# A change to a kernel

A Trainium2 kernel in raw Bass. Each change is traced through the code before it is run; then its result is given, and at the end why.

## The inputs

From the reference program:

~~~python
kernel_name = 'mk_recurrent_d1_jaxref_r4_d57f1f'
~~~

The reference program's inputs, by name, type and shape:

~~~text
L0_attn_hidden_states: float32 [1, 2048, 512]
L0_attn_W_qkv: float32 [512, 4096]
L0_attn_W_z: float32 [512, 2048]
L0_attn_W_b: float32 [512, 16]
L0_attn_W_a: float32 [512, 16]
L0_attn_conv_w: float32 [4096, 4]
L0_attn_dt_bias: float32 [16]
L0_attn_A_log: float32 [16]
L0_attn_norm_weight: float32 [128]
L0_attn_W_out: float32 [2048, 512]
L0_ffn_gate_w: float32 [8, 512]
L0_ffn_w1: float32 [8, 512, 2048]
L0_ffn_b1: float32 [8, 2048]
L0_ffn_w2: float32 [8, 2048, 512]
L0_ffn_b2: float32 [8, 512]
~~~

## The kernel

This version passes the check below. Parts that the changes do not touch are left out, as marked.

~~~python
from contextlib import ExitStack
import concourse.bass as bass
import numpy as np
from concourse import mybir
P = 128
T, D = 2048, 512
KEY_HEADS, HEADS, HD = 8, 16, 128
KW = 4
EXPERTS, DFF, TOP = 8, 2048, 2
LN_EPS, L2_EPS, RMS_EPS = 1e-5, 1e-6, 1e-6
NT = T // P
ND = D // P
SB = 512
NSB = T // SB
CPS = SB // P
REP = HEADS // KEY_HEADS
NCH = CPS * REP
NAB = 2 * HEADS + EXPERTS
SERIES = 9
B32 = 32
NQD = P // B32
NPROB = NQD * NCH
KQ_LIFE = 4
SPLIT = P // NPROB
VM = B32 // SPLIT
# ... lines 26 to 33 left out
TPX = NT // XPARTS
FP = 8
FW = DFF // FP
# ... lines 37 to 44 left out
def constants():
    i = np.arange(P)
    begin = np.zeros((P, VM, B32))
# ... lines 48 to 50 left out
    parts = {
# ... lines 52 to 57 left out
        "begin": begin.reshape(P, VM * B32),
    }
    at, where = 0, {}
# ... lines 61 to 68 left out
rows_out eg0 eg1 dec0 dec1 begin0 begin1 a_out a_in v_out vt_in v_x kq_x
xT smallT ab_turned sums score_parts scores_sum rows_turned
proj_k proj_q proj_v0 proj_v1 z_proj pair_kq keys queries solved state_add out_add lev_y32 lev_z32 lev_y64 lev_z64
sw_hi xn_hi ab_T ab_in exp_steps exp_sum rows
tap_k tap_q tap_v0 tap_v1 act_k act_q act_v0 act_v1 carry z_gate q_sq k_rem v_tok U squares y32 z32 y64 inv w_hi
softplus_steps router_steps stats var shift xn xn_lo beta softplus router rows_zero
conv_k conv_q conv_v0 conv_v1 nk nk_eps nk_beta c_neg c_rem q_eps CP E k_turned q_turned v_turned V_diag S_zero R S ms og w_lo_kq
half_pow rstd sw_lo k_len qd factor product solve_step w_lo_vz
up_hi gelu ffn_hi gate_tanh wo_hi ogT_hi
h_lo acc0 acc gate wo_scaled ogT_lo gated og_swap
ffn_lo wo_lo out_sum
up down s_sum
""".split()
def build(nc, x, small_w, group_w, conv_w, dt_bias, a_log, norm_w, w_out, w1, b1, w2, b2, const, where, og_dram, out):
    f32, f32r, u32 = mybir.dt.float32, mybir.dt.float32r, mybir.dt.uint32
    ALU, ACT, AX = mybir.AluOpType, mybir.ActivationFunctionType, mybir.AxisListType
    MUL, ADD, SUB = ALU.mult, ALU.add, ALU.subtract
    top = ExitStack()
    with top:
        S_ = {n: top.enter_context(nc.semaphore(n)) for n in SEMAPHORES}
        def alloc(ctx, name, free, dtype=f32, side="left"):
            return ctx.enter_context(nc.sbuf_tensor(name, [P, *free], dtype, side=side))
        bank = [top.enter_context(nc.psum_tensor(f"bank{i}", [P, 512], f32)) for i in range(8)]
        eg_dram = nc.dram_tensor("eg_dram", (NT, HEADS, P), f32, kind="Internal").ap()
# ... lines 93 to 98 stand in the diff
        C = {n: cst[:, a:b] for n, (a, b) in where.items() if b <= kept}
        xn_life = ExitStack()
        xn_hi = alloc(xn_life, "xn_hi", [ND, T], f32r, side="right")
        xn_lo = alloc(xn_life, "xn_lo", [ND, T], f32r, side="right")
        rw = alloc(top, "rw", [TOP, NT])
        expert = alloc(top, "expert", [8], u32)
        bias1 = alloc(top, "bias1", [TOP, DFF // P])
        att = ExitStack()
        w_hi, w_lo, cvx = {}, {}, {}
        w_raw = alloc(att, "w_raw", [2, ND, P])
        for k in ("k", "q"):
            w_hi[k] = alloc(att, f"w_hi_{k}", [ND, P], f32r)
        for k in ("k", "q"):
            w_lo[k] = alloc(att, f"w_lo_{k}", [ND, P], f32r)
        w_hi["v0"], w_lo["v0"] = (alloc(att, f"w_{n}_v0", [ND, P], f32r) for n in ("hi", "lo"))
        E = alloc(att, "E", [CPS, REP * P])
        w_hi["v1"], w_lo["v1"] = (alloc(att, f"w_{n}_v1", [ND, P], f32r) for n in ("hi", "lo"))
        alloc(att, "gap_z", [16])
        w_hi["z"], w_lo["z"] = (alloc(att, f"w_{n}_z", [ND, REP * HD], f32r) for n in ("hi", "lo"))
        for k in ORDER:
            cvx[k] = alloc(att, f"cvx_{k}", [SB + KW - 1])
# ... lines 120 to 122 left out
        vS = alloc(att, "vS", [REP, SB])
# ... lines 124 to 128 left out
        kqT = alloc(att, "kqT", [KQ_LIFE, CPS, 2, P])
# ... lines 130 to 147 left out
        ab_T = alloc(p1, "ab_T", [SB])
# ... lines 149 to 152 left out
        ab = alloc(p1, "ab", [NT, NAB])
        score_part = alloc(p1, "score_part", [EXPERTS])
        scores = alloc(p1, "scores", [EXPERTS])
        best = alloc(p1, "best", [8])
        expert_f = alloc(p1, "expert_f", [8])
        pick = alloc(p1, "pick", [TOP, EXPERTS])
        picked = alloc(p1, "picked", [NT, EXPERTS])
        lmax = alloc(p1, "lmax", [NT])
        lsum = alloc(p1, "lsum", [NT])
        beta = alloc(p1, "beta", [NT, HEADS])
        g = alloc(p1, "g", [NT, HEADS])
        eg = alloc(p1, "eg", [NT, HEADS])
        p1.close()
        p2b = ExitStack()
        A_in = alloc(p2b, "A_in", [B32 * B32])
        V = alloc(p2b, "V", [2, VM, B32])
        prod = alloc(p2b, "prod", [VM, B32])
        alloc(p2b, "gap", [40])
# ... lines 171 to 178 stand in the diff
        R = alloc(p2b, "R", [REP, HD])
        U = alloc(p2b, "U", [2, REP, HD])
        k_rem.append(alloc(p2b, "k_rem1", [CPS, REP, HD]))
        og = alloc(p2b, "og", [2, REP, HD])
        squares = alloc(p2b, "squares", [REP, HD])
        S = alloc(p2b, "S", [REP, HD])
        v_tok = alloc(p2b, "v_tok", [REP, CPS, HD])
        decb = alloc(p2b, "decb", [2, REP * P])
        p2b.close()
        p2.close()
        att.close()
        p3 = ExitStack()
        raw = alloc(p3, "ffn_raw", [2, ND * FW])
        fw = {(n, h, 0): alloc(p3, f"ffn_w{n}_{h}0", [ND * FW], f32r) for n in (1, 2) for h in ("hi", "lo")}
        p3.close()
        x_res = alloc(top, "x_res", [2, D])
        y_out = alloc(top, "y_out", [2, D])
        wo_hi2 = alloc(top, "wo_hi2", [HEADS // WO, D], f32r)
        wo_lo2 = alloc(top, "wo_lo2", [HEADS // WO, D], f32r)
        hid = alloc(top, "hid", [2, SB])
        h_hi = alloc(top, "h_hi", [2, NF, SB], f32r)
        h_lo = alloc(top, "h_lo", [2, NF, SB], f32r)
# ... lines 201 to 233 left out
        def toks(sb):
            return slice(sb * SB, (sb + 1) * SB)
# ... lines 236 to 247 left out
        def tiles(p):
            return slice(CPS * p, CPS * (p + 1))
        def gate_cols(p):
            return slice(CPS * HEADS * p, CPS * HEADS * (p + 1))
        def gate_bank(n):
            width = CPS * HEADS
            return bank[7][:, 256 + n * width:256 + (n + 1) * width]
        def twice(a, n=REP):
            return a.rearrange("p (o t) -> p o t", o=1).to_broadcast([P, n, P])
        def Cn(b, ch):
            return CP[:, b % 2, ch, :]
        def PT(b, ch):
            return CP[:, 2 + b % 3, ch, :]
        def CnPT(b, ch):
            lo, hi = b % 2, 2 + b % 3
            return CP[:, lo:hi + 1:hi - lo, ch, :]
        def quads(t, q, at, n):
            return t[q * B32:(q + 1) * B32, :, at:at + n]
        def psum_heads(ps, n):
            return ps.rearrange("p (c t) -> p c t", c=NCH)
        def w_kq(gr, kind):
            return 2 * gr + ("k", "q").index(kind) + 1
        def w_vz(gr, kind):
            return 4 * gr + {"v0": 1, "v1": 2, "z": 4}[kind]
# ... lines 272 to 278 stand in the diff
            return 4 * p + 2
        def exp_y(p):
            return 4 * p + 3
        def exp_b(p):
            return 4 * p + 4
        def exp_g(p):
            return 4 * p + 5
        def split3(pe, ps, lh, ll, rh, rl, first, last):
            pe.matmul(ps, lh, rh, start=first, stop=False)
            pe.matmul(ps, lh, rl, start=False, stop=False)
            return pe.matmul(ps, ll, rh, start=False, stop=last)
        def tensor(pe):
            def turn_x(t):
                if t >= 3:
                    pe.wait_ge(S_["xn_lo"], t - 2)
                pe.wait_ge(S_["xn"], t + 1)
                for k in range(ND):
                    i = pe.transpose(turn_bank(t)[:, k * P:(k + 1) * P], x_in[:, t, k * P:(k + 1) * P], C["ident"])
                i.then_inc(S_["xT"], 1)
            def small(sb):
# ... lines 299 to 303 left out
                elif sb == 3:
# ... lines 305 to 322 left out
            def turn_rates(p):
# ... lines 324 to 327 left out
                elif p:
                    pe.wait_ge(S_["ab_T"], p + 2 if p == 1 else NSB)
                for n, src in enumerate((eg, decay)):
                    flat = src[:, :, :].rearrange("p t h -> p (t h)")
                    i = pe.transpose(bank[6][0:CPS * HEADS, n * P:(n + 1) * P], flat[:, gate_cols(p)], C["ident"])
                i.then_inc(S_["rows_turned"], 1)
# ... lines 334 to 337 left out
            def project(b, kind):
                gr, sb = b // NSB, b % NSB
                if kind in "kq":
# ... lines 341 to 347 left out
            def project_k(st):
                if is_block(st - 1):
                    pe.wait_ge(S_["z_gate"], CPS * (st - 1) + 1)
                elif st == 0:
                    pe.wait_ge(S_["conv_k"], CONV)
                project(st + 1, "k")
            def project_q(st):
                if is_block(st - 1):
                    pe.wait_ge(S_["z_gate"], CPS * (st - 1) + 2)
                elif st == 0:
# ... lines 358 to 371 left out
            def project_z(st, c):
# ... lines 373 to 377 left out
                elif c == 1:
                    pe.wait_ge(S_["conv_v1"], CONV * st)
                elif c == 2 and is_block(st + 1):
                    pe.wait_ge(S_["conv_k"], CONV * (st + 2))
                elif c == 2:
                    pe.wait_ge(S_["z_gate"], CPS * b + 1)
                elif is_block(st + 1):
# ... lines 385 to 387 left out
                t = slice(sb * SB + c * P, sb * SB + (c + 1) * P)
# ... lines 389 to 391 left out
            def pair_matrices(st, half):
# ... lines 393 to 397 left out
                elif half == 1:
                    pe.wait_ge(S_["CP"], CPS * st + 2)
                for i in range(2):
                    c = 2 * half + i
                    r = pe.matmul(KQ_BANK[half][:, i * 2 * P:(i + 1) * 2 * P], kqT[:, b % KQ_LIFE, c, 0, :], kqT[:, b % KQ_LIFE, c, :, :].rearrange("p a t -> p (a t)"), start=True, stop=True)
                r.then_inc(S_["pair_kq"], 1)
            def join_y32(b):
# ... lines 405 to 407 left out
                for ch in range(NCH):
                    at = slice(ch * B32, (ch + 1) * B32)
# ... lines 410 to 412 left out
            def join_z32(b):
                pe.wait_ge(S_["y32"], b + 1)
                for ch in range(NCH):
                    at = slice(NCH * B32 + ch * B32, NCH * B32 + (ch + 1) * B32)
# ... lines 417 to 430 left out
            def chain_keys(b, i):
# ... lines 432 to 435 left out
                elif n == 2:
# ... lines 437 to 442 left out
                pe.matmul(bank[K_BANK][:, 0:REP * HD], kqT[:, b % KQ_LIFE, i, 0, :], Sf, start=True, stop=True).then_inc(S_["keys"], 1)
# ... lines 444 to 446 left out
                elif p >= 2:
                    pe.wait_ge(S_["og"], p - 1)
                for h in range(REP):
                    at = slice((REP * (n % 2) + h) * HD, (REP * (n % 2) + h + 1) * HD)
# ... lines 451 to 460 left out
            def chain_state(b, i):
                n = CPS * b + i
                if i == 0:
                    pe.wait_ge(S_["k_rem"], b + 1)
                pe.wait_ge(S_["U"], n + 1)
                for h in range(REP):
                    r = pe.matmul(bank[K_BANK][:, h * HD:(h + 1) * HD], k_rem[b % 2][:, i, h, :], U[:, n % 2, h, :], start=True, stop=True)
                r.then_inc(S_["state_add"], 1)
            def chain_out(b, i):
# ... lines 470 to 473 left out
                for h in range(REP):
                    at = slice((REP * (n % 2) + h) * HD, (REP * (n % 2) + h + 1) * HD)
                    r = pe.matmul(bank[O_BANK[p % 2]][:, at], PT(b, REP * i + h), U[:, n % 2, h, :], start=False, stop=h == REP - 1)
                r.then_inc(S_["out_add"], 1)
            def attention_step(st):
                ahead, now, turned, chain = is_block(st + 1), is_block(st), is_block(st - 1), is_block(st - 2)
# ... lines 480 to 483 left out
                if turned:
# ... lines 485 to 487 left out
                if now:
# ... lines 489 to 492 left out
                if turned:
# ... lines 494 to 500 left out
                if turned:
# ... lines 502 to 511 left out
                if turned:
# ... lines 513 to 518 left out
                if now:
                    project_v0(st)
                if turned:
# ... lines 522 to 524 left out
                if turned:
# ... lines 526 to 532 left out
                if turned:
                    join_y64(st - 1)
            def up_part(i, k):
                n, sb = BLOCKS[i // NF]
                ft = i % NF
                fs = slice(ft * P, (ft + 1) * P)
# ... lines 539 to 542 left out
                elif k == 0 and i == 2:
                    pe.wait_ge(S_["CP"], CPS * NU)
                elif k == 0 and i >= 4:
# ... lines 546 to 565 left out
            def down(j):
                n, sb = BLOCKS[j]
                hb = j % 2
                for c in range(CPS):
                    i = j * CPS + c
                    ts = slice(c * P, (c + 1) * P)
# ... lines 572 to 651 left out
            for j in range(NBLK):
                if j == 0:
                    up(1, first=1)
                elif j + 1 < NBLK:
# ... lines 656 to 659 left out
        def scalar(act):
            def turned_x(t):
                src = turn_bank(t)[:, :].rearrange("p (k c) -> p k c", k=ND)
                act.wait_ge(S_["xT"], t + 1)
                act.copy(xn_hi[:, :, t * P:(t + 1) * P], src).then_inc(S_["xn_hi"], 1)
# ... lines 665 to 689 left out
            def rates(p):
                low, at = slice(0, CPS * HEADS), 2 * (p % 2)
# ... lines 692 to 694 left out
                act.wait_ge(S_["rows_turned"], p + 1)
                if p >= 2:
                    act.wait_ge(S_["rows_out"], 32 * (p - 1))
# ... lines 698 to 706 left out
            def split_weights(n):
# ... lines 708 to 711 left out
                elif gr:
# ... lines 713 to 715 left out
            def tap(b, kind):
                nonlocal carries
                carries += 1
                gr, sb = b // NSB, b % NSB
                n = ORDER.index(kind)
                cv = cvx[kind]
                if sb == 0:
                    if b:
                        act.wait_ge(S_[f"act_{kind}"], b)
                    act.copy(cv[:, 0:KW - 1], C["zero"][:, 0:KW - 1]).then_inc(S_["carry"], 1)
                else:
                    act.wait_ge(S_[f"act_{kind}"], b)
                    act.copy(cv[:, 0:KW - 1], cv[:, SB:SB + KW - 1]).then_inc(S_["carry"], 1)
                act.wait_ge(S_[f"proj_{kind}"], b + 1)
                act.wait_ge(S_["carry"], carries)
                act.mul(cv[:, KW - 1:], P_BANK[kind][:, :], taps[:, 4 * gr + n, 0:1]).then_inc(S_[f"tap_{kind}"], 1)
            def silu(b, kind):
                act.wait_ge(S_[f"conv_{kind}"], CONV * (b + 1))
# ... lines 734 to 740 stand in the diff
                            act.wait_ge(S_["qd"], CPS * (b - KQ_LIFE + 1))
                    dst = kqT[:, b % KQ_LIFE, :, "kq".index(kind), :]
# ... lines 743 to 749 stand in the diff
                b = st - 1
                act.wait_ge(S_["z_proj"], CPS * b + c + 1)
                if b >= 2:
                    act.wait_ge(S_["og"], 2 * (b - 2) + c // 2 + 1)
                act.activation(z_gate[:, b % 2, c, :], Z_BANK[c][:, 0:REP * HD], ACT.Silu).then_inc(S_["z_gate"], 1)
# ... lines 755 to 761 stand in the diff
                b = st - 1
                act.wait_ge(S_["k_turned"], b + 1)
                act.wait_ge(S_["c_rem"], b + 1)
                for c in range(CPS):
                    for h in (1, 0):
                        i = act.mul(k_rem[b % 2][:, c, h, :], k_rem[b % 2][:, c, 0, :], c_rem[:, b % 4, c, h:h + 1])
                i.then_inc(S_["k_rem"], 1)
            def put_v(st, half):
                b = st - 1
                act.wait_ge(S_["v_turned"], b + 1)
                if b >= 2:
                    act.wait_ge(S_["factor"], 2 * (b - 2) + 1)
                else:
                    act.wait_ge(S_["k_len"], b + 1)
                for i in range(2):
                    c = 2 * half + i
                    r = act.mul(v_tok[:, :, c, :], v_tok[:, :, c, :], roots[:, b % 4, c:c + 1])
                r.then_inc(S_["v_tok"], 1)
            def put_y32(b):
# ... lines 781 to 783 left out
                act.copy(Y32[32:64, :, :], bank[LA][32:64, 0:NCH * B32].rearrange("p (c t) -> p c t", c=NCH))
                act.copy(Y32[96:128, :, :], bank[LB][96:128, 0:NCH * B32].rearrange("p (c t) -> p c t", c=NCH)).then_inc(S_["y32"], 1)
            def put_z32(b):
                act.wait_ge(S_["lev_z32"], b + 1)
                at = slice(NCH * B32, 2 * NCH * B32)
                act.copy(VY64[32:64, :, 0:32], bank[LA][32:64, at].rearrange("p (c t) -> p c t", c=NCH))
                act.copy(VT[0:32, b % 2, :, 32:64], bank[LA][0:32, at].rearrange("p (c t) -> p c t", c=NCH))
                act.copy(VT[64:96, b % 2, :, 96:128], bank[LB][64:96, at].rearrange("p (c t) -> p c t", c=NCH)).then_inc(S_["z32"], 1)
            def put_y64(b):
                act.wait_ge(S_["lev_y64"], b + 1)
                if b:
                    act.wait_ge(S_["lev_z64"], b)
                act.copy(VY64[64:128, :, :], bank[LA][64:128, :].rearrange("p (c t) -> p c t", c=NCH)).then_inc(S_["y64"], 1)
            def put_z64(b):
                act.wait_ge(S_["lev_z64"], b + 1)
                act.copy(VT[0:64, b % 2, :, 64:128], bank[LB][0:64, :].rearrange("p (c t) -> p c t", c=NCH)).then_inc(S_["inv"], 1)
            def chain_U(b, i):
                n = CPS * b + i
# ... lines 802 to 809 stand in the diff
                p = n // 2
                act.wait_ge(S_["out_add"], n + 1)
                if p >= 2 and i % 2 == 0:
                    act.wait_ge(S_["og"], p - 1)
                if n:
                    act.wait_ge(S_["squares"], n)
                for h in range(REP):
                    at = (REP * (n % 2) + h) * HD
                    r = act.activation(squares[:, h, :], bank[O_BANK[p % 2]][:, at:at + HD], ACT.Square, accum_out=ms[:, p % 2, REP * (n % 2) + h:REP * (n % 2) + h + 1])
                r.then_inc(S_["squares"], 1)
            def store_blocks(b, quads):
                act.wait_ge(S_["CP"], CPS * (b + 1))
                if b >= 2:
                    act.wait_ge(S_["a_in"], 16 * (b - 1))
                for q in quads:
                    r = slice(q * B32, (q + 1) * B32)
                    dst = a_dram[b % 2, q * NCH:(q + 1) * NCH, :, :].rearrange("c s t -> s c t")
# ... lines 827 to 833 left out
            def attention_step(st):
                ahead, now, turned, chain = is_block(st + 1), is_block(st), is_block(st - 1), is_block(st - 2)
# ... lines 836 to 838 left out
                if turned:
# ... lines 840 to 842 left out
                if turned:
# ... lines 844 to 846 left out
                if now and st and st % NSB == 0:
                    for n in range(2, 4):
                        split_weights(group * len(PARTS) + n)
                if turned:
                    put_z(st, 0)
                if now:
                    store_blocks(st, (2, 3))
                if turned:
# ... lines 855 to 857 left out
                if turned:
# ... lines 859 to 863 left out
                if turned:
# ... lines 865 to 875 left out
                if turned:
# ... lines 877 to 879 left out
                if turned:
# ... lines 881 to 888 left out
                if now and st % NSB == 2 and group + 1 < KEY_HEADS:
                    for n in range(2):
                        split_weights((group + 1) * len(PARTS) + n)
                if turned:
# ... lines 893 to 895 left out
                if now:
                    tap(st, "v0")
                if turned:
                    put_z(st, 3)
                if now and st and st % NSB == 0:
                    for n in range(4, len(PARTS)):
                        split_weights(group * len(PARTS) + n)
                if turned:
# ... lines 904 to 906 left out
                if turned:
# ... lines 908 to 946 left out
            def split_out(m):
# ... lines 948 to 950 left out
                elif m == 3:
# ... lines 952 to 1065 left out
        def vector(dve):
            def stats_of(q):
# ... lines 1068 to 1073 left out
                r = slice(q * TPX, (q + 1) * TPX)
# ... lines 1075 to 1078 left out
            def shifts(q):
                r = slice(q * TPX, (q + 1) * TPX)
                dve.wait_ge(S_["rstd"], q + 1)
                dve.scalar_tensor_tensor(shift[:, r], moments[:, r, 0], -1.0, rstd[:, r], MUL, MUL).then_inc(S_["shift"], 1)
            def low_part(t):
                dst = slice(t * P, (t + 1) * P)
# ... lines 1085 to 1140 left out
            def convolve(b, kind):
# ... lines 1142 to 1145 left out
                for j in range(1, KW):
                    if j > 1:
                        dve.wait_ge(S_[f"conv_{kind}"], CONV * b + j - 1)
                    at = slice(KW - 1 - j, KW - 1 - j + SB)
# ... lines 1150 to 1153 left out
            def key_norms(st, half):
                b, bb = st, st % 4
                gr, sb = b // NSB, b % NSB
                r2 = slice(2 * half, 2 * half + 2)
                cg, h0 = slice(sb * CPS + 2 * half, sb * CPS + 2 * half + 2), REP * gr
# ... lines 1159 to 1165 left out
                if b >= 4 and half == 0:
                    dve.wait_ge(S_["v_tok"], 2 * (b - 4) + 2)
                    dve.wait_ge(S_["k_rem"], b - 3)
# ... lines 1169 to 1179 left out
            def key_remains(st):
                b, bb = st, st % 4
                cg, h0 = slice(b % NSB * CPS, (b % NSB + 1) * CPS), REP * (b // NSB)
# ... lines 1183 to 1186 left out
                half, i = c // 2, c % 2
                dve.wait_ge(S_["E"], CPS * b + c + 1)
                if b >= 3 and c == 0:
                    dve.wait_ge(S_["out_add"], CPS * (b - 2))
                ps = KQ_BANK[half][:, i * 2 * P:(i + 1) * 2 * P].rearrange("p (a t) -> p a t", a=2)
                for h in range(REP):
                    r = dve.scalar_tensor_tensor(CnPT(b, REP * c + h), ps, c_neg[:, bb, c, h:h + 1], twice(E[:, c, h * P:(h + 1) * P], 2), MUL, MUL)
                r.then_inc(S_["CP"], 1)
            def query_norms(b):
                bb = b % 4
                dve.wait_ge(S_["q_sq"], b + 1)
                dve.tensor_scalar(q_sq[:, bb, :], q_sq[:, bb, :], L2_EPS, RMS_EPS * HD, ADD, MUL).then_inc(S_["q_eps"], 1)
            def diagonal(b):
                dve.wait_ge(S_["vt_in"], 64 * (b + 1))
                if b:
                    dve.wait_ge(S_["lev_y64"], b)
                for q, dst in ((0, VY64[0:32, :, 0:32]), (1, VY64[32:64, :, 32:64]), (2, Y32[64:96, :, :])):
# ... lines 1204 to 1224 stand in the diff
                cols = slice(part * P, (part + 1) * P)
                dve.wait_ge(S_["w_hi"], n + 1)
                i = dve.tensor_tensor(w_lo[kind][:, :, cols], w_raw[:, n % 2, :, :], w_hi[kind][:, :, cols].bitcast(f32), SUB)
                i.then_inc(S_["w_lo_kq" if kind in "kq" else "w_lo_vz"], 1)
            def chain_R(b, i):
                n = CPS * b + i
                cg, h0 = b % NSB * CPS + i, REP * (b // NSB)
                dve.wait_ge(S_["keys"], n + 1)
                if i % 2 == 0:
                    dve.wait_ge(S_["v_tok"], 2 * b + i // 2 + 1)
                if n:
                    dve.wait_ge(S_["solved"], n)
                for h in range(REP):
                    r = dve.scalar_tensor_tensor(R[:, h, :], bank[K_BANK][:, h * HD:(h + 1) * HD], decay[:, cg, h0 + h:h0 + h + 1],
                                                 v_tok[:, h, i, :], MUL, SUB)
                r.then_inc(S_["R"], 1)
            def decayed_query(n):
                b, i = n // CPS, n % CPS
                dve.wait_ge(S_[f"dec{n % 2}"], 16 * (n // 2 + 1))
                dve.wait_ge(S_["act_q"], b + 1)
                if n >= 2:
                    dve.wait_ge(S_["queries"], n - 1)
                dve.tensor_tensor(qd[:, n % 2, :, :], twice(kqT[:, b % KQ_LIFE, i, 1, :]), decb[:, n % 2, :].rearrange("p (h t) -> p h t", h=REP), MUL).then_inc(S_["qd"], 1)
            def zero_state(b):
# ... lines 1249 to 1256 stand in the diff
                cg, h0 = b % NSB * CPS + i, REP * (b // NSB)
                dve.wait_ge(S_["state_add"], n + 1)
                for h in range(REP):
                    r = dve.scalar_tensor_tensor(S[:, h, :], S[:, h, :], total[:, cg, h0 + h:h0 + h + 1], bank[K_BANK][:, h * HD:(h + 1) * HD], MUL, ADD)
                r.then_inc(S_["S"], 1)
                if i == CPS - 1 and (b + 1) % NSB == 0 and b + 1 < NU:
                    zero_state(b + 1)
            def variance(p):
                b, half = p // 2, p % 2
                m3 = ms[:, half, :].rearrange("p (c h) -> p c h", c=2)
                dst = norms[:, (b + 2) % 4, CPS:2 * CPS].rearrange("p (c h) -> p c h", c=2) if half == 0 else m3
                qe = q_sq[:, b % 4, 2 * half:2 * half + 2].rearrange("p (c o) -> p c o", o=1).to_broadcast([P, 2, REP])
                dve.wait_ge(S_["squares"], 2 * p + 2)
                dve.wait_ge(S_["q_eps"], b + 1)
                dve.scalar_tensor_tensor(dst, m3, 1.0 / HD, qe, MUL, ADD).then_inc(S_["ms"], 1)
            def gated(p):
                b, half = p // 2, p % 2
                scale = roots[:, (b + 2) % 4, CPS:2 * CPS] if half == 0 else ms[:, half, :]
                dve.wait_ge(S_["factor"], p + 1)
                dve.wait_ge(S_["z_gate"], CPS * b + 2 * half + 2)
                if p:
                    dve.wait_ge(S_[f"og_out{(p - 1) % 2}"], 16 * ((p - 1) // 2 + 1))
                else:
                    dve.wait_ge(S_["router"], 2)
                for i in range(2):
                    for h in range(REP):
                        at = (REP * i + h) * HD
                        r = dve.scalar_tensor_tensor(og[:, i, h, :], bank[O_BANK[p % 2]][:, at:at + HD], scale[:, REP * i + h:REP * i + h + 1],
                                                     z_gate[:, b % 2, 2 * half + i, h * HD:(h + 1) * HD], MUL, MUL)
                r.then_inc(S_["og"], 1)
            def attention_step(st):
                ahead, now, turned, chain, gone = is_block(st + 1), is_block(st), is_block(st - 1), is_block(st - 2), is_block(st - 3)
                def next_query(i):
                    n = CPS * (st - 2) + i + 1
                    if 0 <= n < NCHUNK:
# ... lines 1292 to 1299 stand in the diff
                if now and st > 1 and st % NSB == 1:
                    for n in range(4, len(PARTS)):
                        split_weights(st // NSB * len(PARTS) + n)
                if gone:
                    variance(2 * (st - 3) + 1)
                if now:
                    pairs(st, 0)
                    pairs(st, 1)
                if gone:
                    gated(2 * (st - 3) + 1)
                if now:
                    key_norms(st, 1)
                if chain:
                    chain_S(st - 2, 0)
                if now:
                    pairs(st, 2)
                    pairs(st, 3)
                    key_remains(st)
# ... lines 1318 to 1321 left out
                if turned:
# ... lines 1323 to 1326 left out
                if now and st and st % NSB == 0:
# ... lines 1328 to 1331 left out
                if turned:
# ... lines 1333 to 1345 left out
                if turned:
# ... lines 1347 to 1357 left out
                if now and st % NSB == 2 and st // NSB + 1 < KEY_HEADS:
# ... lines 1359 to 1362 left out
                if turned:
                    query_norms(st - 1)
                    turn_v(st - 1)
                if now:
# ... lines 1367 to 1402 left out
            def turned_og(t):
                tb = t % 2
                for m in range(4):
                    hs = slice(4 * m, 4 * m + 4)
# ... lines 1407 to 1471 left out
            low_parts(6)
            convolve(0, "v0")
            gate_start(2)
            convolve(0, "v1")
            gate_series(2)
            low_parts(7)
            for c in range(CPS):
                scan(1, c)
            key_norms(1, 0)
            pairs(1, 0)
            pairs(1, 1)
            key_norms(1, 1)
            pairs(1, 2)
            pairs(1, 3)
            key_remains(1)
            convolve(2, "k")
            gate_start(3)
# ... lines 1489 to 1502 stand in the diff
            for j in range(NBLK):
                n, sb = BLOCKS[j]
                if j + 1 < NBLK:
                    up(j + 1)
                if n == 9 and sb == 0:
                    scale_out(0)
                if n == 10 and sb == 2:
                    scale_out(1)
                if n == 14 and sb == 2:
                    scale_out(2)
                if n == len(FPARTS) - 1 and sb == 2:
                    scale_out(3)
                if j == NBLK - 1:
                    turned_og(0)
                down(j)
                if n:
                    for u in swaps(n):
# ... lines 1520 to 1531 left out
        def gpsimd(pool):
            def root(q):
                r = slice(q * TPX, (q + 1) * TPX)
                pool.wait_ge(S_["var"], q + 1)
                pool.tensor_tensor(rstd[:, r], rstd[:, r], neg_half_pow[:, 0:TPX], ALU.pow).then_inc(S_["rstd"], 1)
            def clear_inverse():
                pool.wait_ge(S_["xT"], 9)
# ... lines 1539 to 1543 left out
            def lengths_and_factor(b):
                if is_block(b):
                    pool.wait_ge(S_["nk_eps"], b + 1)
                if b >= 4:
                    pool.wait_ge(S_["v_tok"], 2 * (b - 4) + 2)
                pool.wait_ge(S_["ms"], 2 * (b - 2) + 1)
                at = slice(0 if is_block(b) else CPS, 2 * CPS)
# ... lines 1551 to 1554 left out
            def eliminate(b, first, last):
# ... lines 1556 to 1559 left out
                for j in range(first, last):
                    n, m = B32 - 1 - j, j // SPLIT + 1
                    at = slice(j * B32 + j + 1, (j + 1) * B32)
# ... lines 1563 to 1568 left out
                    pool.tensor_tensor(V[:, vb, 0:m, j + 1:B32], V[:, vb, 0:m, j + 1:B32], prod[:, 0:m, 0:n], ADD).then_inc(S_["solve_step"], 1)
            def split_weights(n):
                gr, (kind, part) = n // len(PARTS), PARTS[n % len(PARTS)]
                cols = slice(part * P, (part + 1) * P)
                pool.wait_ge(S_["w_hi"], n + 1)
                pool.tensor_tensor(w_lo[kind][:, :, cols], w_raw[:, n % 2, :, :], w_hi[kind][:, :, cols].bitcast(f32), SUB).then_inc(S_["w_lo_vz"], 1)
            def attention_step(st):
                now, turned, chain, gone = is_block(st), is_block(st - 1), is_block(st - 2), is_block(st - 3)
                if gone:
                    factor(2 * (st - 3) + 1)
                if turned:
                    eliminate(st - 1, 20, 28)
                if turned:
                    eliminate(st - 1, 28, SOLVES)
                if now:
# ... lines 1584 to 1588 left out
                elif now:
                    lengths(st)
                if now:
# ... lines 1592 to 1594 left out
                if now:
# ... lines 1596 to 1642 left out
        def sync(sp):
            index = []
            def load_part(n):
# ... lines 1646 to 1649 left out
                elif kind == "z":
                    sp.wait_ge(S_["w_lo_vz"], 4 * gr + part + 1)
                elif gr:
                    sp.wait_ge(S_["w_lo_vz"], 4 * (gr - 1) + 3 + n % 2)
                sp.dma_start(w_raw[:, n % 2, :, :], group_w[gr, :, :, at:at + P]).then_inc(S_[f"w_raw{n % 2}"], 16)
            def load_growth(b, half):
# ... lines 1656 to 1658 left out
                at = slice(sb * CPS + 2 * half, sb * CPS + 2 * half + 2)
                src = eg_dram[at, REP * gr:REP * (gr + 1), :].rearrange("c h t -> c (h t)").partition_broadcast(P)
                sp.dma_start(E[:, 2 * half:2 * half + 2, :], src).then_inc(S_[f"eg{half}"], 16)
            def load_decay(n):
# ... lines 1663 to 1666 left out
                src = dec_dram[sb * CPS + c, REP * gr:REP * (gr + 1), :].rearrange("h t -> (h t)").partition_broadcast(P)
                sp.dma_start(decb[:, n % 2, :], src).then_inc(S_[f"dec{n % 2}"], 16)
# ... lines 1669 to 1672 left out
            def store_blocks(b, quads):
# ... lines 1674 to 1676 left out
                for q in quads:
                    r = slice(q * B32, (q + 1) * B32)
                    dst = a_dram[b % 2, q * NCH:(q + 1) * NCH, :, :].rearrange("c s t -> s c t")
                    sp.dma_start(dst, CP[r, b % 2, :, r]).then_inc(S_["a_out"], 16)
            def load_blocks(b):
# ... lines 1682 to 1684 left out
                src = a_dram[b % 2, :, :, :].rearrange("(c o) s t -> c o (s t)", o=1).to_broadcast([NPROB, SPLIT, B32 * B32])
                sp.dma_start(A_in[:, :], src).then_inc(S_["a_in"], 16)
            def store_inverse(b, parts):
                sp.wait_ge(S_["solve_step"], SOLVES * (b + 1))
                if b >= 2:
                    sp.wait_ge(S_["vt_in"], 64 * (b - 1))
                for u in parts:
                    sp.dma_start(v_dram[b % 2, :, u::SPLIT, :], V[u::SPLIT, b % 2, :, :]).then_inc(S_["v_out"], 16)
            def load_inverse(b):
                sp.wait_ge(S_["v_out"], 64 * (b + 1))
                if b >= 2:
                    sp.wait_ge(S_["solved"], CPS * (b - 1))
                for q in range(NQD):
                    r = slice(q * B32, (q + 1) * B32)
                    src = v_dram[b % 2, q * NCH:(q + 1) * NCH, :, :].rearrange("c s t -> s c t")
                    sp.dma_start(VT[r, b % 2, :, r], src).then_inc(S_["vt_in"], 16)
            def load_kq(b):
                sp.wait_ge(S_["act_k"], b + 1)
                sp.wait_ge(S_["act_q"], b + 1)
                if b:
# ... lines 1705 to 1727 stand in the diff
                t0 = sb * SB + half * 2 * P
                dst = og_dram[t0:t0 + 2 * P, REP * gr * HD:REP * (gr + 1) * HD].rearrange("(c p) d -> p c d", p=P)
                sp.wait_ge(S_["og"], p + 1)
                sp.dma_start(dst, og[:, :, :, :].rearrange("p c h d -> p c (h d)")).then_inc(S_[f"og_out{p % 2}"], 16)
            def attention_step(st):
                ahead, now, turned, chain, gone = is_block(st + 1), is_block(st), is_block(st - 1), is_block(st - 2), is_block(st - 3)
                group = st // NSB
                def next_decay(i):
                    n = CPS * (st - 2) + i + 2
                    if 0 <= n < NCHUNK:
                        load_decay(n)
                next_decay(0)
                next_decay(1)
                if gone:
                    store(2 * (st - 3) + 1)
                if now:
                    load_begin(st)
                if now and st % NSB == 3 and group + 1 < KEY_HEADS:
                    for n in range(2, 4):
                        load_part((group + 1) * len(PARTS) + n)
                if now:
                    store_blocks(st, (0, 1))
                if turned:
                    store_inverse(st - 1, (0, 1))
                if now:
                    load_blocks(st)
                if ahead:
                    load_growth(st + 1, 0)
                    load_growth(st + 1, 1)
                if turned:
                    load_inverse(st - 1)
                if now and st and st % NSB == 0:
# ... lines 1760 to 1770 stand in the diff
                if st == NU + 1:
                    load_ffn(1, 1, index)
# ... lines 1773 to 1778 stand in the diff
                    sp.wait_ge(S_["router"], 1)
                    index.extend(sp.value_load(expert[0:1, k:k + 1], min_val=0, max_val=EXPERTS - 1) for k in range(TOP))
                    load_ffn(0, 1, index)
                    load_ffn(0, 2, index)
                    for k in range(TOP):
                        sp.dma_start(bias1[:, k, :], b1[bass.ds(index[k], 1), :, :].rearrange("e p n -> p (e n)")).then_inc(S_["ffn_bias1"], 16)
            def load_ffn(n, m, index):
                k, f = FPARTS[n]
                i = 2 * n + m - 1
                if m == 1:
                    src = w1[bass.ds(index[k], 1), :, f * FW:(f + 1) * FW].rearrange("e (a p) n -> p (e a) n", p=P)
                else:
                    src = w2[bass.ds(index[k], 1), f * FW:(f + 1) * FW, :].rearrange("e (a p) n -> p (e a) n", p=P)
                if i >= 2:
                    sp.wait_ge(S_["ffn_lo"], i - 1)
                dst = raw[:, i % 2, :].rearrange("p (k n) -> p k n", k=ND if m == 1 else NF)
                sp.dma_start(dst, src).then_inc(S_[f"ffn_raw{i % 2}"], 16)
            def load_out(m):
                hs = slice(m * HEADS // WO, (m + 1) * HEADS // WO)
# ... lines 1798 to 1800 left out
            def load_swap(u):
                t0, e = u // HEADS * SB, u % HEADS
                if u >= 2:
                    sp.wait_ge(S_["og_swap"], u - 1)
                for q in range(NQD):
                    at = e * P + q * B32
                    src = og_dram[t0:t0 + SB, at:at + B32].rearrange("(b i) j -> i b j", i=B32)
                    dst = og_x[q * B32:(q + 1) * B32, u % 2, :].rearrange("p (b j) -> p b j", j=B32)
                    sp.dma_start(dst, src).then_inc(S_[f"og_raw{u % 2}"], 16)
# ... lines 1810 to 1814 left out
            def load_og(t):
                if t >= OG_BUFS:
                    sp.wait_ge(S_["ogT_lo"], 4 * (t - OG_BUFS + 1))
                elif t:
# ... lines 1819 to 1830 left out
            def load_rows(q):
                src = x[0, q * TPX * P:(q + 1) * TPX * P, :].rearrange("(a p) d -> p a d", p=P)
                sp.dma_start(x_in[:, q * TPX:(q + 1) * TPX, :], src).then_inc(S_[f"x{q}"], 16)
            def store_rates(p):
                r, n, at = tiles(p), CPS * HEADS, 2 * (p % 2)
                sp.wait_ge(S_["rows_zero"], p + 1)
                sp.dma_start(eg_dram[r, :, :].rearrange("t h c -> (t h) c"), rows[0:n, at, :]).then_inc(S_["rows_out"], 16)
                sp.dma_start(dec_dram[r, :, :].rearrange("t h c -> (t h) c"), rows[0:n, at + 1, :]).then_inc(S_["rows_out"], 16)
# ... lines 1839 to 1854 left out
            sp.wait_ge(S_["rows_out"], 32)
# ... lines 1856 to 1862 left out
            load_kq(0)
# ... lines 1864 to 1867 left out
            sp.wait_ge(S_["rows_out"], 64)
# ... lines 1869 to 1876 left out
            load_kq(1)
            sp.wait_ge(S_["rows_out"], 96)
# ... lines 1879 to 1883 left out
            sp.wait_ge(S_["rows_out"], 128)
# ... lines 1885 to 1935 left out
def kernel(L0_attn_hidden_states, L0_attn_W_qkv, L0_attn_W_z, L0_attn_W_b, L0_attn_W_a, L0_attn_conv_w, L0_attn_dt_bias,
# ... lines 1937 to 1943 left out
    for gr in range(KEY_HEADS):
        qs, ks = slice(gr * HD, (gr + 1) * HD), slice(kd + gr * HD, kd + (gr + 1) * HD)
        vs = slice(2 * kd + REP * gr * HD, 2 * kd + REP * (gr + 1) * HD)
# ... lines 1947 to 1951 left out
        for at in (kd + gr * HD, gr * HD, 2 * kd + REP * gr * HD, 2 * kd + (REP * gr + 1) * HD):
# ... lines 1953 to 1972 left out
    aps = {k: nc.dram_tensor(k, v.shape, f32, kind="ExternalInput").ap() for k, v in arrays.items()}
    out = nc.dram_tensor("out", (1, T, D), f32, kind="ExternalOutput").ap()
    og_dram = nc.dram_tensor("og_dram", (T, HEADS * HD), f32, kind="Internal").ap()
# ... lines 1976 to 1978 left out
~~~

## The check

Each version is built for the chip and then run in the instruction-level simulator with its race detector on. The run must end, and the outputs must be finite and agree with the reference within bounds. A version can fail by a data race, a semaphore race, a deadlock, NaN or inf, wrong values, a read of memory that it has not written, or a refusal by the build. The simulator fills memory that was never written with NaN and refuses most reads of bytes that still belong to an earlier tile.

## Change 1, to the kernel above

~~~diff
--- before.py
+++ after.py
@@ -93,6 +93,8 @@
         dec_dram = nc.dram_tensor("dec_dram", (NT, HEADS, P), f32, kind="Internal").ap()
         a_dram = nc.dram_tensor("a_dram", (2, NPROB, B32, B32), f32, kind="Internal").ap()
         ogT_dram = nc.dram_tensor("ogT_dram", (NT, P, HEADS, P), f32, kind="Internal").ap()
+        vs_dram = nc.dram_tensor("vs_dram", (B32, NQD, REP * SB), f32, kind="Internal").ap()
+        kq_dram = nc.dram_tensor("kq_dram", (B32, NQD, 2 * SB), f32, kind="Internal").ap()
         v_dram = nc.dram_tensor("v_dram", (2, NPROB, B32, B32), f32, kind="Internal").ap()
         kept, given = where["ones"][0], where["begin"][0]
         cst = alloc(top, "cst", [kept])
@@ -171,8 +173,8 @@
         VT = alloc(p2b, "VT", [2, NCH, P])
         VY64 = alloc(p2b, "VY64", [NCH, 2 * B32])
         Y32 = alloc(p2b, "Y32", [NCH, B32])
-        kq_x = alloc(p2b, "kq_x", [2 * CPS, P])
-        v_x = alloc(p2b, "v_x", [REP * CPS, P])
+        kq_x = alloc(p2b, "kq_x", [NQD * 2 * CPS, B32])
+        v_x = alloc(p2b, "v_x", [NQD * REP * CPS, B32])
         z_gate = alloc(p2b, "z_gate", [2, CPS, REP * HD])
         qd = alloc(p2b, "qd", [2, REP, P])
         k_rem = [alloc(p2b, "k_rem0", [CPS, REP, HD])]
@@ -272,7 +274,7 @@
         def n_ffn(n, m):
             return 2 * n + m
         CONV = 3
-        V_X = KQ_X = 16 * NQD * NQD
+        X_SET = 16 + 16 * NQD
         SOLVES = B32 - 1
         EXP_A, EXP_LOGIT = 1, 1 + 4 * NSB + TOP
         def exp_abs(p):
@@ -734,7 +736,7 @@
                 src = cvx[kind][:, 0:SB]
                 if kind in "kq":
                     if b >= KQ_LIFE:
-                        act.wait_ge(S_["kq_x"], KQ_X * (b - KQ_LIFE + 1))
+                        act.wait_ge(S_["kq_x"], X_SET * (b - KQ_LIFE + 1))
                         if kind == "k":
                             act.wait_ge(S_["keys"], CPS * (b - KQ_LIFE + 1))
                         else:
@@ -743,7 +745,7 @@
                     src = src.rearrange("p (c t) -> p c t", c=CPS)
                 else:
                     if b:
-                        act.wait_ge(S_["v_x"], V_X * b)
+                        act.wait_ge(S_["v_x"], X_SET * b)
                     dst = vS[:, int(kind[1]), :]
                 act.activation(dst, src, ACT.Silu).then_inc(S_[f"act_{kind}"], 1)
             def put_z(st, c):
@@ -755,7 +757,7 @@
             def squares_q(b):
                 act.wait_ge(S_["q_turned"], b + 1)
                 for c in range(CPS):
-                    turned = kq_x[:, 2 * c, :]
+                    turned = kq_x[:, :, :].rearrange("p (b c a) j -> p a c b j", b=NQD, a=2)[:, 0, c, :, :]
                     i = act.activation(turned, turned, ACT.Square, accum_out=q_sq[:, b % 4, c:c + 1])
                 i.then_inc(S_["q_sq"], 1)
             def put_k(st):
@@ -802,8 +804,6 @@
                 act.wait_ge(S_["solved"], n + 1)
                 if n >= 2:
                     act.wait_ge(S_["out_add"], n - 1)
-                elif n == 0:
-                    act.wait_ge(S_["rows_out"], 32 * NSB)
                 act.copy(U[:, n % 2, :, :].rearrange("p h d -> p (h d)"), bank[K_BANK][:, REP * HD:2 * REP * HD]).then_inc(S_["U"], 1)
             def mean_squares(b, i):
                 n = CPS * b + i
@@ -1204,21 +1204,22 @@
                     r = dve.transpose(dst, VT[q * B32:(q + 1) * B32, b % 2, :, q * B32:(q + 1) * B32])
                 r.then_inc(S_["V_diag"], 1)
             def turn_kq(b):
-                dve.wait_ge(S_["kq_x"], KQ_X * (b + 1))
+                dve.wait_ge(S_["kq_x"], X_SET * (b + 1))
                 if b >= 2:
                     dve.wait_ge(S_["state_add"], CPS * (b - 1))
                 elif b:
                     dve.wait_ge(S_["rows_out"], 32 * NSB)
-                kq = kq_x[:, :, :].rearrange("p (c a) t -> p c a t", a=2)
-                dve.transpose(k_rem[b % 2][:, :, 0, :], kq[:, :, 0, :]).then_inc(S_["k_turned"], 1)
+                kq = kq_x[:, :, :].rearrange("p (b c a) j -> p a c b j", b=NQD, a=2)
+                dve.transpose(k_rem[b % 2][:, :, 0, :].rearrange("p c (b j) -> p c b j", b=NQD), kq[:, 0, :, :, :]).then_inc(S_["k_turned"], 1)
                 dve.wait_ge(S_["k_turned"], b + 1)
-                dve.transpose(kq[:, :, 0, :], kq[:, :, 1, :]).then_inc(S_["q_turned"], 1)
+                dve.transpose(kq[:, 0, :, :, :], kq[:, 1, :, :, :]).then_inc(S_["q_turned"], 1)
             def turn_v(b):
-                dve.wait_ge(S_["v_x"], V_X * (b + 1))
+                dve.wait_ge(S_["v_x"], X_SET * (b + 1))
                 if b:
                     dve.wait_ge(S_["R"], CPS * b)
                 for h in range(REP):
-                    r = dve.transpose(v_tok[:, h, :, :], v_x[:, h * CPS:(h + 1) * CPS, :])
+                    src = v_x[:, :, :].rearrange("p (b m) j -> p m b j", b=NQD)[:, h * CPS:(h + 1) * CPS, :, :]
+                    r = dve.transpose(v_tok[:, h, :, :].rearrange("p c (b j) -> p c b j", b=NQD), src)
                 r.then_inc(S_["v_turned"], 1)
             def split_weights(n):
                 gr, (kind, part) = n // len(PARTS), PARTS[n % len(PARTS)]
@@ -1249,8 +1250,6 @@
                 if b:
                     dve.wait_ge(S_["queries"], CPS * b)
                     dve.wait_ge(S_["S"], CPS * b)
-                else:
-                    dve.wait_ge(S_["rows_turned"], NSB)
                 dve.memset(S[:, :, :], 0.0).then_inc(S_["S_zero"], 1)
             def chain_S(b, i):
                 n = CPS * b + i
@@ -1292,8 +1291,6 @@
                         decayed_query(n)
                 if now:
                     key_norms(st, 0)
-                if st == 2:
-                    zero_state(0)
                 if chain:
                     chain_R(st - 2, 0)
                 next_query(0)
@@ -1489,14 +1486,15 @@
             score_parts()
             turn_kq(0)
             diagonal(0)
+            decayed_query(0)
             convolve(2, "q")
             gate_series(3)
-            decayed_query(0)
             query_norms(0)
             turn_v(0)
             convolve(1, "v0")
             for c in range(CPS):
                 scan(2, c)
+            zero_state(0)
             for st in range(2, NU + 3):
                 attention_step(st)
             up(0)
@@ -1705,23 +1703,23 @@
                     sp.wait_ge(S_["q_sq"], b)
                 else:
                     sp.wait_ge(S_["xT"], 12)
-                kqf = kqT[:, b % KQ_LIFE, :, :, :].rearrange("p c a t -> p (c a) t")
-                for to in range(NQD):
-                    for at in range(NQD):
-                        r, q = slice(to * B32, (to + 1) * B32), slice(at * B32, (at + 1) * B32)
-                        sp.dma_start(kq_x[r, :, q], kqf[q, :, r]).then_inc(S_["kq_x"], 16)
+                sp.dma_start(kq_dram.rearrange("i b t -> b i t"), kqT[:, b % KQ_LIFE, :, :, :].rearrange("p c a t -> p (c a t)")).then_inc(S_["kq_x"], 16)
+                sp.wait_ge(S_["kq_x"], X_SET * b + 16)
+                for q in range(NQD):
+                    r = slice(q * B32, (q + 1) * B32)
+                    src = kq_dram.rearrange("i b (m t) -> i (b m) t", t=P)[:, :, r]
+                    sp.dma_start(kq_x[r, :, :], src).then_inc(S_["kq_x"], 16)
             def load_v(b):
                 sp.wait_ge(S_["act_v0"], b + 1)
                 sp.wait_ge(S_["act_v1"], b + 1)
                 if b:
                     sp.wait_ge(S_["v_turned"], b)
-                else:
-                    sp.wait_ge(S_["xT"], 14)
-                vf = vS[:, :, :].rearrange("p h t -> p (h t)").rearrange("p (m t) -> p m t", t=P)
-                for to in range(NQD):
-                    for at in range(NQD):
-                        r, q = slice(to * B32, (to + 1) * B32), slice(at * B32, (at + 1) * B32)
-                        sp.dma_start(v_x[r, :, q], vf[q, :, r]).then_inc(S_["v_x"], 16)
+                sp.dma_start(vs_dram.rearrange("i b t -> b i t"), vS[:, :, :].rearrange("p h t -> p (h t)")).then_inc(S_["v_x"], 16)
+                sp.wait_ge(S_["v_x"], X_SET * b + 16)
+                for q in range(NQD):
+                    r = slice(q * B32, (q + 1) * B32)
+                    src = vs_dram.rearrange("i b (m t) -> i (b m) t", t=P)[:, :, r]
+                    sp.dma_start(v_x[r, :, :], src).then_inc(S_["v_x"], 16)
             def store(p):
                 b, half = p // 2, p % 2
                 gr, sb = b // NSB, b % NSB
@@ -1760,11 +1758,9 @@
                     for n in range(4, len(PARTS)):
                         load_part(group * len(PARTS) + n)
                 next_decay(2)
+                next_decay(3)
                 if turned:
                     load_v(st - 1)
-                if now:
-                    load_kq(st)
-                next_decay(3)
                 if now and st % NSB == 1 and group + 1 < KEY_HEADS:
                     for n in range(2):
                         load_part((group + 1) * len(PARTS) + n)
@@ -1773,6 +1769,8 @@
                     load_ffn(1, 2, index)
                 if chain:
                     store(2 * (st - 2))
+                if now:
+                    load_kq(st)
                 if st == NU - 1:
                     sp.wait_ge(S_["w_lo_vz"], w_vz(KEY_HEADS - 1, "z"))
                     sp.wait_ge(S_["proj_q"], NU)
~~~

### Trace

**Step 1. The hunks, in order.**
- Two DRAM tensors appear, `vs_dram` and `kq_dram`, each [32, 4, 1024], single-buffered.
- `kq_x` and `v_x` go from [8, 128] to [32, 32].
- `V_X = KQ_X = 256` becomes `X_SET = 16 + 64 = 80`. The ACT waits on `kq_x` and `v_x` follow.
- `squares_q` reads a [P, 4, 32] view.
- `chain_U` loses `rows_out` 128 at n = 0.
- `turn_kq` and `turn_v` use the block-major views.
- `zero_state(0)` loses `rows_turned` 4 and moves from step 2 to before the step loop.
- `decayed_query(0)` moves ahead of `convolve(2, "q")` and `gate_series(3)`.
- `load_kq` and `load_v` bounce through DRAM. `load_v(0)` loses `xT` 14.
- In the SP step, `next_decay(3)` moves before `load_v`, and `load_kq(st)` moves after `store(2 * (st - 2))`.

**Step 2. Space.** `kq_x` held 8·128 = 1024 floats and now holds 32·32 = 1024. `v_x` is the same. No SBUF address moves.

**Step 3. Index map of the key/query bounce.** The store puts partition 32b+i at `kq_dram[i, b, :]`. Its destination view is [4, 32, 1024] against a [128, 1024] source. `load_blocks` already pairs a [32, 4, 1024] view with `A_in[:, :]`, so a shape split of this kind builds. The load gives `kq_x[32q+i, 8b+m, j]` = source[32b+i, m, 32q+j]. A 32×32 transpose puts it at partition 32q+j, column 32b+i, which is token by feature. The index m = 2c+a matches "(b c a)". Both target tensors, `kq_dram` and `kq_x`, are filled completely: in the load q runs 0..3 and b·m runs 0..31.

**Step 4. Operands.** The `turn_kq` source is [128, c 4 (step 64), b 4 (step 256), j 32]: partition plus three free dims, innermost run 32, SBUF to SBUF. The destination has the same shape. The Trainium skill's VectorE page says the DVE transpose works in 32×32 blocks, which is what each run of 32 supplies. For v, "(b m)" has m = 8 = REP·CPS, and the h slice takes 4h..4h+3, matching `vS` [h, c·t]. `squares_q` accumulates 4·32 = 128 values; the tables page says the accumulator adds along the free dim. The loads' DMA rows are 128 B: slow, not illegal.

**Step 5. Are the counts unambiguous?** For b = 0, one DMA brings `kq_x` to 16, SP waits 0+16, four more bring it to 80, and `turn_kq(0)` waits 80. For b = 1, SP first waits `q_sq` 1. That follows `q_turned` 1, which follows `kq_x` 80, so set 0 has all landed and 96 can come only from the store. For b = 31 the base is 2480, reached through `q_sq` 31, and the wait is 2496. On `v_x`, `v_turned` b follows `v_x` 80b. No mixed fill occurs.

**Step 6. Bounce buffers with one slot.** Can store b overwrite `kq_dram` while loads b-1 read it? `q_sq` b implies `kq_x` 80b, hence those loads finished. `v_turned` b does the same for `vs_dram`. The DMA page says queue order does not order a write and a read; `sp.wait_ge(S_["kq_x"], X_SET * b + 16)` supplies the order. The in-place squares on `kq_x` precede `q_sq`.

**Step 7. Overwriting the sources.** `silu` for k/q at b ≥ 4 waits 80(b-3), set b-4 complete. `vS` at b waits 80b, set b-1 complete. Both include the store that reads the source.

**Step 8. The dropped `xT` 14.** It guarded `v_x` against PE reads of x tiles up to 13. `load_v(0)` still waits for `act_v0` 1. `silu(0, "v0")` waits for convolve(0, "v0"), which DVE issues after `low_parts(6)`. If eight parts hold two tiles each, that part needs `xn_hi` of tiles 12 and 13, produced after `xT` 14. The `XPARTS` line is left out, but this reading fits 14 exactly. The dropped wait appears to be carried by that chain.

**Step 9. SP order.** `next_decay(3)` loads n = 4(st-2)+5 into slot n%2, so it needs decayed query 4(st-2)+3, which DVE makes in `next_query(2)`. Could DVE sit in `turn_v(st-1)` before that? `turn_v(b)` waits `R` ≥ 4b, all four R of block st-2, so it stands after `chain_R(st-2, 3)`. `next_query(0)` directly follows `chain_R(.,0)`; the other placements are left out but plausibly follow suit. `load_kq(st)` now follows the wait for `og` 2(st-2)+1. `turn_kq(st)` belongs to the next DVE step, so no circle is visible: `gated(2(st-2))` does not need that load.

**Step 10. `decayed_query(0)` before `gate_series(3)`.** It needs `dec0` 16. If `load_decay(0)` stood after SP's wait for `rows_out` 128, that wait would need `gate_series(3)` and DVE would block it. Its call is left out. Decay rows of tile 0 are ready at `rows_out` 32, so an early load is natural. For memory, `qd` lies between `z_gate` and `k_rem0`, and `turn_kq(0)` already fills `k_rem0` at this point. An overlap of `qd` with scratch of `gate_series(3)` cannot be seen.

**Step 11. Dropped `rows_turned` 4 and `rows_out` 128.** They guarded S and U, presumably lying over `eg` and `rows`. Now `zero_state(0)` follows `turn_v(0)` and `scan(2, c)`. `turn_v(0)` needs `load_v(0)`. If SP issues that after `sp.wait_ge(S_["rows_out"], 128)`, then `rows_out` 128 is known to DVE before S is cleared. It is also known to ACT before U, through `v_tok`, `R` and `solved`. The place of `load_v(0)` is left out. Were it before that wait, S could be cleared while PE still transposes `eg`. `turn_kq(1)` keeps its own `rows_out` 128, but it runs in step 2, later than the clear, so it does not help S. This one stays open.

**Step 12. Weighing.** The data path and counts of the bounce close fully. Printed lines show no certain fault. The riskiest access is the memset of S without `rows_turned`; what may close it is `turn_v(0)`'s wait on `v_x`, if its load is late on SP. A failure would first be a data race on S or U, with a deadlock at `dec0` next. The forecast leans to a pass, with moderate confidence.

Verdict before the run: it passes the check (chance of passing: 62 in 100).

### Result

The version failed with a data race.

~~~text
RaceCondition: Single-core race (core 0)
WRITE(S) without proper synchronization with prior op READ(eg) which is PE instruction #361, but this WRITE is only synchronized with PE instructions through #311.
Prior Instruction I-3114 :  PE Matmult wait:S[ab_T]>=4 out=[dt.float32@bank6_set:[[512, 64], [1, 128]]] in=[dt.float32@cst_set:[[268, 128], [1, 128]], dt.float32@eg_set+192:[[256, 128], [1, 64]]] start_tensor_calc=True stop_tensor_calc=True is_transpose=True tile_size=(128, 64) tile_position=(0, 0) 
Current Instruction I-20568 : DVE Memset out=[dt.float32@S_set:[[256, 128], [1, 256]]] mode=Const constant=0  update:S[S_zero]++1
~~~

## Trying a fix

Step 11 left this open: the memset of `S` (I-20568) overtakes PE #361, the `eg_set+192` transpose of `turn_rates(3)`; DVE knows PE only through #311. `zero_state(0)` needs `rows_turned` 4 again, at its new place. `chain_U` lost its `rows_out` 128 likewise; no printed line surely replaces it.

~~~diff
--- before.py
+++ after.py
@@ -805,4 +805,6 @@
                 if n >= 2:
                     act.wait_ge(S_["out_add"], n - 1)
+                elif n == 0:
+                    act.wait_ge(S_["rows_out"], 32 * NSB)
                 act.copy(U[:, n % 2, :, :].rearrange("p h d -> p (h d)"), bank[K_BANK][:, REP * HD:2 * REP * HD]).then_inc(S_["U"], 1)
             def mean_squares(b, i):
@@ -1251,4 +1253,6 @@
                     dve.wait_ge(S_["queries"], CPS * b)
                     dve.wait_ge(S_["S"], CPS * b)
+                else:
+                    dve.wait_ge(S_["rows_turned"], NSB)
                 dve.memset(S[:, :, :], 0.0).then_inc(S_["S_zero"], 1)
             def chain_S(b, i):
~~~

`rows_turned` 4 follows both transposes of the last rates, so the memset comes after every PE read of `eg`. `rows_out` 128 does the same for `U` after the row stores. No count or address changes. The earlier place of the wait could deadlock only if PE needed `key_norms(2, 0)` first, which is unlikely. A later race hidden by this one, perhaps from the moved loads, is the larger risk. Chance of passing: 82 in 100.

The patched version read memory that it had not written, or went out of bounds.

~~~text
RuntimeError: Attempt to read data for sbuf tensor qd (id: 85) accessed memory that's potentially conflicting with
  - tmp2 (line 90, 
~~~

### A second try, on top of the first

The first try's race on `S` is no longer reported; the run now stops at a fault that race hid. A read of `qd` meets bytes that belong to `tmp2`; the message is cut after `line 90,`. Step 10 left this overlap open. Change 1 moved `decayed_query(0)` ahead of `convolve(2, "q")` and `gate_series(3)`. Convolutions work on `cvx`, so `tmp2` is likely scratch of `gate_series(3)`: DVE fills `qd[:, 0]`, the series then writes `tmp2` over it, and PE's query matmul reads `qd` too late. No wait at the reader can save a value overwritten before its use. The write of `qd` has to follow the last use of `tmp2`, so the call returns to its place after `gate_series(3)`, still before `query_norms(0)`. The bounce and the other moves stay.

~~~diff
--- before.py
+++ after.py
@@ -1491,7 +1491,7 @@
             turn_kq(0)
             diagonal(0)
-            decayed_query(0)
             convolve(2, "q")
             gate_series(3)
+            decayed_query(0)
             query_norms(0)
             turn_v(0)
~~~

This is the order of the passing kernel, so `qd` is the last writer of its bytes again. `decayed_query(0)` waits only for `dec0` 16 and `act_q` 1, both available there before, and its first printed consumer is the chain of step 2. No count changes. The remaining risk is another hidden fault, such as the early clear of `S` or the dropped `xT` 14, though the run got past both of those writes. Chance of passing: 85 in 100.

The patched version passed the check.

The run confirms the two orders together: `S` cleared behind `rows_turned` 4, and `qd` written after `gate_series(3)`. It was not run on a chip. Both faults are cured; the early place of `decayed_query(0)` is given up. The `rows_out` 128 before `U` was not tested alone and may be more order than needed. That `gate_series(3)` uses `tmp2`, and that PE made the failing read, were guesses at left-out lines.

## Why change 1 failed

Before change 1, `dve.wait_ge(S_["rows_turned"], NSB)` protected the clear of `S` wherever the call stood. The increment sits on the second transpose of each pair, and the Trainium skill's TensorE page says matmuls complete in program order, so the `eg` read has ended too.

The deciding rule comes from the skill's architecture overview: engines run independently, and unsynchronised access to the same memory is a real hazard. On a chip, zeros could enter the growth rows of the last 512 tokens. Whether timing would expose it was not run.

The second fault has another rule: a buffer that reuses closed scratch may be filled only after the last use of the bytes that it shares with that scratch, read or write. The fill of `qd` and the call of `gate_series(3)` both stand in DVE's program, and their order there, together with the semaphore waits inside the series, kept the rule before the change. The waits of `decayed_query(0)`, on `dec0` and `act_q`, say nothing of the scratch. That the series is what writes `tmp2` is likely; its body is left out.

The trace in hindsight. Step 11 named the right pair, then left it open on "If SP issues that after `sp.wait_ge(S_["rows_out"], 128)`". Step 12 let that unproved edge carry a pass.

The print argued against it. `load_kq(0)` stands after `rows_out` 32 and `load_kq(1)` after 64. `load_v(0)` had its own `xT` 14 guard, which would be idle behind `rows_out` 128, since the last of the four rate pairs needs the last x tiles. `turn_kq` asks for `rows_out` 128 only at b = 1, after the moved memset. No printed DVE wait before the moved memset covers `rows_turned` 4.

Step 10 raised the overlap of `qd` with scratch of `gate_series(3)` and said it "cannot be seen". The second message shows that `qd` overlaps `tmp2`. Step 12 did not list it and ranked a deadlock at `dec0` second; the first run had passed that wait by the time of the memset, which comes later in DVE order.

The doubt about `U` remains unconfirmed: the patched version has `rows_out` 128 again, so no run shows what happens without it once `S` is ordered. Step 8 closed the `xT` 14 removal on a guessed chain. The patched version passes without that wait, so its removal does no harm in this check.

To carry over. When a wait before the first write of a buffer that reuses closed allocations is deleted, or the write is moved earlier, find a remaining order from the last reader and the last writer of the old bytes, by waits or explicit drains; between compute instructions off PE, program order serves only as part of such a chain. If none can be shown, treat a fault as likely, and do not let an order guessed from left-out lines carry a pass.
